# A change to a kernel

A Trainium2 kernel in raw Bass. Each change is traced through the code before it is run; then its result is given, and at the end why.

## The inputs

From the reference program:

~~~python
kernel_name = 'mk_rec_standalone_d1_rec_r8_ea7a4e'
_drawn_inputs = setup_inputs
def setup_inputs(seed: int=0):
    np.random.seed(seed)
    _w = jnp.asarray
    def _rec_inputs():
        import jax
        import jax.numpy as jnp
        _rk = jax.random.key(seed)
        r_input = -0.000520686 + 1.00062 * jax.random.normal(jax.random.fold_in(_rk, 1), (512, 64, 16), jnp.float32)
        return r_input
    r_input = _rec_inputs()
    def _L0_rec_setup():
        import jax, jax.numpy as jnp
        import numpy as np
        BATCH, FIELDS, EMBED = (256, 64, 16)
        LAYERS = [128, 128, 128]
        key = jax.random.key(seed)
        ks = jax.random.split(key, 7)
        inp = {'input': jax.random.normal(ks[0], (BATCH, FIELDS, EMBED), dtype=jnp.float32)}
        in_ch = [FIELDS * FIELDS, FIELDS * LAYERS[0], FIELDS * LAYERS[1]]
        for i, (cin, cout) in enumerate(zip(in_ch, LAYERS)):
            scale = 1.0 / np.sqrt(cin)
            inp[f'W{i}'] = jax.random.uniform(ks[1 + 2 * i], (cout, cin), jnp.float32, -scale, scale)
            inp[f'b{i}'] = jax.random.uniform(ks[2 + 2 * i], (cout,), jnp.float32, -scale, scale)
        return inp
    _L0_rec_all = _L0_rec_setup()
    _L0_rec_in = {k: v for k, v in _L0_rec_all.items() if k in ('W0', 'b0', 'W1', 'b1', 'W2', 'b2')}
    del _L0_rec_all
    return {'r_input': r_input, 'L0_rec_W0': _L0_rec_in['W0'], 'L0_rec_b0': _L0_rec_in['b0'], 'L0_rec_W1': _L0_rec_in['W1'], 'L0_rec_b1': _L0_rec_in['b1'], 'L0_rec_W2': _L0_rec_in['W2'], 'L0_rec_b2': _L0_rec_in['b2']}
def setup_inputs(seed=0):
    import zlib
    import numpy as np
    out = dict(_drawn_inputs(seed))
    spreads = {}
    factors = {}
    for name, (base, spread) in spreads.items():
        noise = np.random.default_rng([zlib.crc32(name.encode()), seed]).standard_normal(out[name].shape)
        drawn = base * np.exp(spread * noise) if base else spread * noise
        out[name] = jnp.asarray(drawn.astype(out[name].dtype))
    for name, factor in factors.items():
        out[name] = (out[name] * factor).astype(out[name].dtype)
    return out
~~~

## The kernel

This version passes the check below. Parts that the changes do not touch are left out, as marked.

~~~python
from contextlib import ExitStack
import concourse.bass as bass
from concourse import mybir
F32 = mybir.dt.float32
F32R = mybir.dt.float32r
ALU = mybir.AluOpType
ACT = mybir.ActivationFunctionType
AX = mybir.AxisListType
B, F, D = 512, 64, 16
O = 128
P = 128
L = 3
TILE_B = P // D
HALF = P // 2
HALF_B = TILE_B // 2
TILES = 4
GROUP = TILES * P
GROUP_B = TILES * TILE_B
GROUPS = B // GROUP_B
QUARTERS = 4
QG = GROUPS // QUARTERS
QB = B // QUARTERS
ZT = F // 4 + 1
ZLAST = F // 2
ZCOPIES = 3
UPPER_LOWER, LOWER_UPPER = slice(ZLAST, 2 * ZLAST), slice(2 * ZLAST, 3 * ZLAST)
ZSLOTS = 6
PARTED = tuple(range(1, 15, 2))
WHOLE = tuple(t for t in range(ZT - 1) if t not in PARTED)
PN = len(PARTED)
ZHSLOTS = 2
CF = 4
CHUNK = CF * O
CHUNKS = F // CF
YB = 4
HELPED = (1, 4, 7, 10, 13)
HN = len(HELPED)
SUMMED = tuple(c for c in range(CHUNKS) if c not in HELPED)
SCALED = (3, 9, 15)
SCALED_LAST = (3, 9, 12)
LAST_TILES = (GROUPS - 1) * TILES
HSLOTS = 3
POOL_STEPS = HN + 1
LAYER2_AT = 12
OWN_AT = 11
GRAM = HALF_B * F
QUARTER_PARTS = 8
W_PARTS = 8
QUARTER_AT = [CHUNKS + 2 + k for k in range(QUARTER_PARTS)]
LOWER_AT = 4
SUM_AT = 6
TURN_AT = LAYER2_AT + CHUNKS
LOWER_AFTER = 3
ROWS_AT = (34, 40, 46)
W2_AT = 14
W1_AHEAD = 2
W1_FIRST = 6
EARLY = slice(0, P)
LATER = slice(P, GROUP)
LSLOTS = 8
W2_LOAD_AT = [k * 3 // 2 for k in range(W_PARTS)]
LATER_AT = [3 + t * 11 // ZT for t in range(ZT)]
LATER_LEFT_PARTS_AT, LATER_LEFT_LOWER_AT = LATER_AT[-1] - 2, LATER_AT[-1] - 1
LATER_UPPER_AT = LATER_AT[-1] + 1
LATER_LOWER_AT = LATER_AT[-1] + 2
LATER_PRODUCTS = (6, (0, 1, 4, 3, 3))
AHEAD_AT = [9 + t * 46 // (ZT - 1) for t in range(ZT)]
LEFT_PARTS_AT = AHEAD_AT[-1] - 5
LEFT_LOWER_AT = AHEAD_AT[-1] - 4
SPLIT_AT = AHEAD_AT[-1] + 1
AHEAD_FIRST_AT = [24 + t * 31 // (ZT - 1) for t in range(ZT)]
LATER_PARTED_AT = [{t: LATER_AT[t] - k for t in PARTED} for k in (2, 1)]
PARTED_FIRST_AT = [{AHEAD_FIRST_AT[t] - k: t for t in PARTED} for k in (6, 4)]
PARTED_AT = [{AHEAD_AT[t] - k: t for t in PARTED} for k in (6, 4)]
PRODUCTS_FIRST_AT = ((0, 0, 0, 0, 0), (2, 1, 1, 1, 2), (2, 1, 2, 1, 2), (2, 0, 0, 0, 0))
PRODUCTS_AT = ((2, 1, 1, 1, 1), (1, 1, 1, 1, 1), (1, 1, 1, 1, 1), (1, 0, 0, 0, 0))
def zslot(t):
    return t % ZSLOTS
def layer2_at(n, j):
    return LAYER2_AT + 2 if n == 0 and j == 1 else LAYER2_AT
def last_in(t, slots):
    return max(range(t % slots, ZT, slots))
def cin_kernel(nc, x, w0, b0, w1, b1, w2, b2, out):
    with ExitStack() as ctx:
        def sb(name, shape, dt=F32):
            return ctx.enter_context(nc.sbuf_tensor(name, shape, dt))
        def ps(name, shape):
            return ctx.enter_context(nc.psum_tensor(name, shape, F32))
        def sem(name):
            return ctx.enter_context(nc.semaphore(name))
# ... lines 91 to 119 left out
        sums = sb("sums", [P, L, B])
        sums0, sums1 = sums[:, 0], sums[:, 1]
        sums2_from_1 = sums[:].rearrange("p l b -> p (l b)")[:, 2 * B - QB:]
        w1raw = w2t[:].rearrange("p f o -> p (f o)")
        w2raw = gram[:].rearrange("p f b -> p (f b)")
        zfirst = [prod[:, i] for i in range(HSLOTS)] + [acc[:, 0]]
        zflat = z[:].rearrange("p t n -> p (t n)")
        zlater = [zflat[:, k * (GROUP - P):(k + 1) * (GROUP - P)] for k in range(LSLOTS)]
        xraw = zflat[0:GROUP_B, 0:2 * F * D]
        w0raw, w0sum = w2raw[:, 0:F * F], w2raw[:, F * F:2 * F * F]
        zturned = zflat[:, ZSLOTS * GROUP - (ZT - 1) * P:]
        scratch = sums[:].rearrange("p l b -> p (l b)")
        xturned, zturned_left = scratch[:, 0:2 * F], scratch[:, 2 * F:2 * F + ZCOPIES * ZLAST]
        w0pair, w0pair_left = zturned, scratch[:, 4 * F:4 * F + ZCOPIES * ZLAST]
        outs = zflat[:, 0:(B // P) * L * O].rearrange(
            "p (r n) -> p r n", r=B // P)
        y = [ps(f"y{i}", [P, CHUNK]) for i in range(YB)]
        l0 = ps("l0", [P, GROUP])
        l2p = ps("l2p", [P, 2, CHUNK])
        xt = ps("xt", [P, TILES, F])
        l2 = xt[:].rearrange("p t f -> p (t f)")[:, 0:QB]
        w0_loaded = sem("w0_loaded")
        w1_loaded = sem("w1_loaded")
        w2_loaded = sem("w2_loaded")
        bias_loaded = sem("bias_loaded")
        ones_set = sem("ones_set")
        consts_made = sem("consts_made")
        ident_made = sem("ident_made")
        x_loaded = sem("x_loaded")
        x_turned = sem("x_turned")
        x_made = sem("x_made")
        xturned_made = sem("xturned_made")
        zturned_made = sem("zturned_made")
        w0sum_made = sem("w0sum_made")
        far_w0sum_made = sem("far_w0sum_made")
        w0pair_made = sem("w0pair_made")
        w1_turned = sem("w1_turned")
        w1_rest_loaded = sem("w1_rest_loaded")
        w1h_made = sem("w1h_made")
        w1l_made = sem("w1l_made")
        later_loaded = [sem(f"later_loaded{i}") for i in range(LSLOTS)]
        bias_made = sem("bias_made")
        prep_made = sem("prep_made")
        wh_made = sem("wh_made")
        w2_turned = sem("w2_turned")
# ... lines 165 to 177 left out
        early_turned = sem("early_turned")
# ... lines 179 to 194 left out
        l2_made = sem("l2_made")
        l2_used = sem("l2_used")
        sums_made = sem("sums_made")
        turned = sem("turned")
        outs_made = sem("outs_made")
        stored = sem("stored")
        W0_STEPS = -(-ZT // 4)
        def w0_bank(r):
            return r % YB
        def w0_uses(bank):
            return sum(w0_bank(r) == bank for r in range(W0_STEPS))
        def weights(to, r, rows):
            if r < W0_STEPS - 1:
                tiles = [t for t in PARTED if t // 4 == r]
                i, step = PARTED.index(tiles[0]), tiles[-1] - tiles[0] if len(tiles) > 1 else 1
                return to[:, i:i + len(tiles), :], y[w0_bank(r)][:].rearrange("p (t o) -> p t o", o=O)[
                    :, tiles[0] % 4:tiles[-1] % 4 + 1:step, :]
            return w0left[rows, :], y[w0_bank(r)][rows, 0:O]
        def z_rows(t):
            return P if t < ZT - 1 else ZCOPIES * ZLAST
        def in_last(tile):
            return isinstance(tile, int) and tile >= LAST_TILES
        def scaled_in(tile):
            return SCALED_LAST if in_last(tile) else SCALED
        def add_steps(scaled, upto):
            return sum(1 if c in scaled else CF for c in SUMMED if c <= upto)
        SN = add_steps(SCALED, CHUNKS)
        def added_before(tile):
            if in_last(tile):
                return SN * LAST_TILES + SN + add_steps(SCALED_LAST, CHUNKS) * (tile - LAST_TILES)
            return SN * tile + SN
        def added(tile, c):
            return added_before(tile) + add_steps(scaled_in(tile), c)
        def tile_added(tile):
            return added_before(tile + 1)
        def scaled_at(tile, c):
            before = len(SCALED) * tile
            if in_last(tile):
                before = len(SCALED) * LAST_TILES + len(SCALED_LAST) * (tile - LAST_TILES)
            return before + scaled_in(tile).index(c) + 1
        def x2_ready(tile):
            return tile + 3
        def layer2_ready(tile):
            return tile + 3
        def pool_at(tile, step):
            return POOL_STEPS * tile + (POOL_STEPS + 1 + step)
        FIRST, LAST = slice(0, TILES - 1), slice(TILES - 1, TILES)
        def columns(tiles):
            return slice(tiles.start * P, tiles.stop * P)
        def groups(engine, body):
            body(0, "first")
            for n in range(1, GROUPS - 1):
                body(n, "inner")
            body(GROUPS - 1, "last")
        block = ctx.enter_context(nc.Block())
        @block.sync
        def _(sp):
            def slot_free(n, t):
                if t in PARTED:
                    sp.wait_ge(zl_made, PN * n + PARTED.index(t) + 1)
                else:
                    sp.wait_ge(z_used, ZT * n + t + 1)
            def copies(t, to, cols, loaded):
                shift = 2 * t
                if t < ZT - 1:
                    for half in range(2):
                        sp.dma_start(to[half * F:(half + 1) * F, :],
                                     xg[shift + half:shift + half + F, cols]).then_inc(loaded, 16)
                else:
                    rows = z_rows(t)
                    sp.dma_start(to[0:rows, :], xg[shift:shift + rows, cols]).then_inc(loaded, 32)
            def first_front():
                sp.dma_start(b0c[:], b0.rearrange("(p a) -> p a", a=1)).then_inc(bias_loaded, 16)
                sp.dma_start(b2c[:], b2.rearrange("(p a) -> p a", a=1)).then_inc(bias_loaded, 16)
                sp.dma_start(b1r[:], b1.rearrange("(a o) -> a o", a=1).to_broadcast((P, O))).then_inc(bias_loaded, 16)
                sp.wait_ge(x_made, 1)
                sp.wait_ge(w1_loaded, 16 * W1_FIRST)
                for t in range(ZT):
                    if t >= LSLOTS:
                        slot_free(0, t - LSLOTS)
                    if t == 2:
                        sp.wait_ge(prep_made, W0_STEPS)
                    copies(t, zlater[t % LSLOTS], LATER, later_loaded[t % LSLOTS])
            def front(n):
                sp.wait_ge(z_made, ZT * n)
                sp.wait_ge(xt_made, n)
                for half in range(2):
                    sp.dma_start(xg[half * F:(half + 1) * F, :].rearrange("f (b d) -> f b d", d=D),
                                 x[n * GROUP_B:(n + 1) * GROUP_B].rearrange("b f d -> f b d")).then_inc(xg_loaded, 16)
                sp.wait_ge(xg_loaded, 32 * n)
                if n == 1:
                    sp.wait_ge(z_used, ZT)
                for t in range(ZT):
                    if t >= ZSLOTS:
                        slot_free(n, t - ZSLOTS)
                    elif n > 1:
                        slot_free(n - 1, last_in(t, ZSLOTS))
                    copies(t, z[:, zslot(t), :], slice(0, GROUP), b_loaded[zslot(t)])
            first_front()
            for n in range(1, GROUPS):
                front(n)
            for r in range(B // P):
                sp.wait_ge(outs_made, r + 1)
                sp.dma_start(out[r * P:(r + 1) * P, :], outs[:, r, :]).then_inc(stored, 16)
            sp.wait_ge(stored, 16 * (B // P))
        def zin(n, t):
            return zlater[t % LSLOTS] if n == 0 else z[:, zslot(t), :]
        def w0_block(half, first):
            rows = slice(first % F, first % F + F // 2) if half else slice(0, F)
            cols = slice(half * (F // 2), (half + 1) * (F // 2))
            to = half * F * (F // 2) + (first - half * (F // 2)) * (F // 2)
            to = w0sum[:, to:to + (rows.stop - rows.start) * (F // 2)]
            return (to.rearrange("o (r c) -> o r c", c=F // 2),
                    w0raw.rearrange("o (r c) -> o r c", c=F)[:, rows, cols],
                    w0raw.rearrange("o (c r) -> o r c", r=F)[:, rows, cols])
        def diagonals(of, offset, parts):
            of = of[:, offset:offset + F]
            return bass.AP(of.tensor, of.offset, [list(of.ap[0])] + parts)
        @block.gpsimd
        def _(pool):
            pool.sem_inc(pool_step, POOL_STEPS + 1)
            pool.sem_inc(x2_made, 2)
            nc.gpsimd.memset(ident[:], 0.0)
            nc.gpsimd.memset(own[:], 1.0).then_inc(ones_set, 1)
            pool.wait_ge(ones_set, 1)
            nc.gpsimd.affine_select(out=ident[:], in_=ident[:], compare_op=ALU.not_equal, fill=1.0, base=0,
                                    pattern=[[-1, P]], channel_multiplier=1).then_inc(ident_made, 1)
            nc.gpsimd.affine_select(out=own[:], in_=own[:], compare_op=ALU.is_ge, fill=0.0, base=0,
                                    pattern=[[-D, TILE_B]], channel_multiplier=1).then_inc(ones_set, 1)
            pool.wait_ge(ones_set, 2)
            nc.gpsimd.affine_select(out=own[:], in_=own[:], compare_op=ALU.is_ge, fill=0.0, base=D - 1,
                                    pattern=[[D, TILE_B]], channel_multiplier=-1).then_inc(consts_made, 1)
            def product(n, t):
                rows, to = z_rows(t), zin(n, t)
                cols = LATER if n == 0 else slice(0, GROUP)
                if n == 0:
                    pool.wait_ge(later_loaded[t % LSLOTS], 32 * (t // LSLOTS + 1))
                else:
                    of_group = len(range(zslot(t), ZT, ZSLOTS))
                    pool.wait_ge(b_loaded[zslot(t)], 32 * (of_group * (n - 1) + t // ZSLOTS + 1))
                nc.gpsimd.tensor_tensor(to[0:rows, :], to[0:rows, :], xg[0:rows, cols], ALU.mult).then_inc(z_made, 1)
            def add_products(tile, h):
                pool.wait_ge(prod_made, HN * tile + (HN + h + 1))
                pool.wait_ge(pool_step, pool_at(tile, h - 1))
                if h == 1:
                    pool.wait_ge(x2_made, x2_ready(tile - 1))
                    nc.gpsimd.tensor_tensor(pacc[:], prod[:, 0], prod[:, 1], ALU.add).then_inc(pool_step, 1)
                else:
                    nc.gpsimd.tensor_tensor(pacc[:], pacc[:], prod[:, h % HSLOTS], ALU.add).then_inc(pool_step, 1)
            def combine(tile, slot):
                pool.wait_ge(acc_step, tile_added(tile))
                pool.wait_ge(pool_step, pool_at(tile, HN - 1))
                nc.gpsimd.tensor_tensor(pacc[:], pacc[:], acc[:, slot], ALU.add).then_inc(pool_step, 1)
                pool.wait_ge(pool_step, pool_at(tile, HN))
                nc.gpsimd.tensor_tensor(pacc[:, 0:2], pacc[:, 0:2], pacc[:, 2:4], ALU.add).then_inc(pool_step, 1)
                pool.wait_ge(pool_step, pool_at(tile, HN + 1))
                pool.wait_ge(l2p_made, layer2_ready(tile - 2))
                nc.gpsimd.tensor_tensor(x2[:, slot], pacc[:, 0], pacc[:, 1], ALU.add).then_inc(x2_made, 1)
            def body(n, kind):
                ahead = iter(range(ZT))
                for j in range(TILES):
                    tile = n * TILES + j
                    def products(step):
                        if kind == "first" and j == 0:
                            for _ in range(LATER_PRODUCTS[1][step]):
                                product(0, next(later))
                        elif kind != "last":
                            for _ in range((PRODUCTS_FIRST_AT if kind == "first" else PRODUCTS_AT)[j][step]):
                                product(n + 1, next(ahead))
                    products(0)
                    if kind != "first" or j > 0:
                        combine(tile - 1, (j - 1) % 2)
                    for h in range(1, HN):
                        products(h)
                        add_products(tile, h)
            pool.wait_ge(w0_loaded, 16)
            to, a, b = w0_block(1, F)
            nc.gpsimd.tensor_tensor(to, a, b, ALU.add).then_inc(far_w0sum_made, 1)
            later = iter(range(ZT))
            for _ in range(LATER_PRODUCTS[0]):
                product(0, next(later))
            groups(pool, body)
        @block.scalar
        def _(act):
            act.sem_inc(l2p_used, 1)
            act.sem_inc(l2_used, 1)
            act.sem_inc(prod_made, HN)
            for half in range(2):
                act.dma_start(xraw[:, half * F * D:(half + 1) * F * D],
                              x[0:GROUP_B].rearrange("b f d -> b (f d)")).then_inc(x_loaded, 16)
            act.dma_start(w0raw, w0).then_inc(w0_loaded, 16)
            for k in range(W_PARTS):
                part = slice(k * F * O // W_PARTS, (k + 1) * F * O // W_PARTS)
                act.dma_start(w1raw[:, part], w1[:, part]).then_inc(w1_loaded if k < W1_FIRST else w1_rest_loaded, 16)
            def part_upper(n, t):
                i = PN * n + PARTED.index(t)
                cols = LATER if n == 0 else slice(0, GROUP)
                act.wait_ge(z_made, ZT * n + t + 1)
                if i >= ZHSLOTS:
                    before = i - ZHSLOTS
                    act.wait_ge(z_used, ZT * (before // PN) + PARTED[before % PN] + 1)
                nc.scalar.copy(zh[:, i % ZHSLOTS, cols], zin(n, t)).then_inc(zh_made, 1)
            def left_parts(n):
                t = ZT - 1
                rows = slice(0, z_rows(t))
                cols = LATER if n == 0 else slice(0, GROUP)
                act.wait_ge(z_made, ZT * n + t + 1)
                if n > 0:
                    act.wait_ge(z_used, ZT * n)
                nc.scalar.copy(zleft[rows, cols], zin(n, t)[rows, :]).then_inc(left_made, 1)
            def fields(n, tiles, first):
                act.wait_ge(xt_made, n + 1)
                if not first:
                    act.wait_ge(acc_step, tile_added((n - 1) * TILES + (tiles.stop - 1)))
                    act.wait_ge(prod_made, HN * TILES * n - HN * TILES + HN * (tiles.stop + 1))
                    act.wait_ge(bd_made, TILES * n - TILES + tiles.stop)
                nc.scalar.copy(x0t[:, tiles, :], xt[:, tiles, :]).then_inc(x0t_made, 1)
            def upper(n, tiles):
                cols = columns(tiles)
                if n == 0:
                    cols = EARLY if tiles == FIRST else LATER
                    act.wait_ge(*((early_l0_made, 1) if tiles == FIRST else (z_used, ZT)))
                elif tiles == FIRST:
                    act.wait_ge(z_used, ZT * n + ZT)
                else:
                    act.wait_ge(x1l_made, 2 * n + 1)
                    act.wait_ge(y_made, CHUNKS * TILES * n)
                nc.scalar.activation(x1h[:, cols], l0[:, cols], ACT.Identity, bias=b0c[:, 0:1]).then_inc(x1h_made, 1)
            def layer2_out(tile, to):
                act.wait_ge(l2p_made, layer2_ready(tile))
                nc.scalar.copy(gram[:, :, bass.ds(to, TILE_B)].rearrange("p f (k b) -> p f k b", k=2),
                               l2p[:, :, 0:GRAM].rearrange("p k (b f) -> p f k b", f=F))
                nc.scalar.copy(sums1[:, bass.ds(tile * TILE_B, TILE_B)].rearrange("p (k b) -> p k b", k=2),
                               l2p[:, :, GRAM:GRAM + HALF_B]).then_inc(l2p_used, 1)
            def quarter_out(q):
                act.wait_ge(l2_made, q)
                nc.scalar.activation(sums2_from_1[:, bass.ds(q * QB, QB)], l2, ACT.Identity,
                                     bias=b2d[:, 0:1]).then_inc(l2_used, 1)
            def row_out(r):
                act.wait_ge(turned, r + 1)
                nc.scalar.copy(outs[:, r, :], l0[:, 0:L * O]).then_inc(outs_made, 1)
            def w2_out(c):
                act.wait_ge(w2_turned, c + 1)
                nc.scalar.copy(w2t[:, CF * c:CF * c + CF, :], l2p[:, c % 2, :].rearrange("p (f o) -> p f o", o=O)) \
                    .then_inc(w2_kept, 1)
            def w1_upper(k):
                act.wait_ge(w1_turned, k + 1)
                nc.scalar.copy(w1h[:, k, :], l2p[:, k % 2, :]).then_inc(w1h_made, 1)
            def load_w2(k):
                part = slice(k * F * O // W_PARTS, (k + 1) * F * O // W_PARTS)
                act.dma_start(w2raw[:, part], w2[:, part]).then_inc(w2_loaded, 16)
            def body(n, kind):
                act.wait_ge(x0t_made, 2 * n + 1)
# ... lines 448 to 491 left out
            def scale(tile, j, c):
                act.wait_ge(y_made, CHUNKS * tile + c + 1)
                for k in range(CF):
                    f = CF * c + k
                    of = y[c % YB][:, k * O:(k + 1) * O]
                    last = nc.scalar.activation(of, of, ACT.Copy, scale=x0t[:, j, f:f + 1])
                last.then_inc(y_scaled, 1)
            def multiply(tile, j, c):
                h = HELPED.index(c)
                act.wait_ge(y_made, CHUNKS * tile + c + 1)
                before = h - HSLOTS if h >= HSLOTS else max(range(h, HN, HSLOTS))
                act.wait_ge(pool_step, pool_at(tile, max(before, 1) - (POOL_STEPS if h < HSLOTS else 0)))
                for k in range(CF):
                    f = CF * c + k
                    last = nc.scalar.activation(prod[:, h % HSLOTS, k, :], y[c % YB][:, k * O:(k + 1) * O],
                                                ACT.Copy, scale=x0t[:, j, f:f + 1])
                last.then_inc(prod_made, 1)
            act.wait_ge(xturned_made, 1)
            for tiles in (FIRST, LAST):
                fields(0, tiles, True)
            for i in range(W0_STEPS):
                act.wait_ge(early_turned, i + 1)
                if i < W0_STEPS - 1:
                    nc.scalar.copy(zfirst[i].rearrange("p t c -> p (t c)"), l2p[:, i % 2, :]).then_inc(early_z_made, 1)
                else:
                    rows = slice(0, z_rows(ZT - 1))
                    nc.scalar.copy(zleft[rows, EARLY], l2p[rows, i % 2, EARLY]).then_inc(early_left_made, 1)
            act.wait_ge(w0sum_made, 3)
            act.wait_ge(far_w0sum_made, 1)
            for r in range(W0_STEPS):
                if r < W0_STEPS - 1:
                    near = diagonals(w0sum, 8 * r * (F // 2), [[F // 2, 8], [F * F // 2, 2], [F // 2 + 1, F // 2]])
                    to = w0pair[:, 8 * r * F:8 * (r + 1) * F].rearrange("p (s h i) -> p s h i", h=2, i=F // 2)
                else:
                    near = diagonals(w0sum, F // 2 * (F // 2), [[0, ZCOPIES], [F // 2 + 1, F // 2]])
                    to = w0pair_left.rearrange("p (k i) -> p k i", i=ZLAST)
                nc.scalar.copy(to, near).then_inc(w0pair_made, 1)
            for r in range(W0_STEPS):
                act.wait_ge(prep_made, r + 1)
                if r < W0_STEPS - 1:
                    for t in range(4 * r, 4 * r + 4):
                        if t in WHOLE:
                            nc.scalar.copy(w0t[:, WHOLE.index(t), :], y[w0_bank(r)][:, t % 4 * O:(t % 4 + 1) * O])
                part, of = weights(w0h, r, slice(0, z_rows(ZT - 1)))
                nc.scalar.copy(part, of).then_inc(wh_made, 1)
            for k in range(W1_AHEAD):
                w1_upper(k)
            act.wait_ge(bias_made, 1)
            upper(0, FIRST)
            groups(act, body)
            layer2_out(GROUPS * TILES - 1, (QG * TILES - 1) * TILE_B)
            quarter_out(QUARTERS)
            row_out(B // P - 1)
        @block.vector
        def _(dve):
            dve.sem_inc(acc_step, SN)
            def part_lower(n, t):
                i = PN * n + PARTED.index(t)
                cols = LATER if n == 0 else slice(0, GROUP)
                dve.wait_ge(zh_made, i + 1)
                nc.vector.tensor_tensor(zl[:, i % ZHSLOTS, cols], zin(n, t),
                                        zh[:, i % ZHSLOTS, cols].bitcast(F32), ALU.subtract).then_inc(zl_made, 1)
            def left_lower(n):
                dve.wait_ge(left_made, n + 1)
                cols = LATER if n == 0 else slice(0, GROUP)
                part = zleft[LOWER_UPPER, cols]
                nc.vector.tensor_tensor(part, zin(n, ZT - 1)[LOWER_UPPER, :], part.bitcast(F32),
                                        ALU.subtract).then_inc(left_lowered, 1)
            def own_rows(tile, j):
                dve.wait_ge(l2p_made, layer2_ready(tile - 2))
                dve.wait_ge(own_made, 1)
                shape = [P, HALF_B, F]
                nc.vector.tensor_tensor(bd[:, j % 2, 0:GRAM].rearrange("p (b f) -> p b f", f=F),
                                        x0t[:, j, :].unsqueeze(1).to_broadcast(shape),
                                        own_half[:].unsqueeze(2).to_broadcast(shape), ALU.mult).then_inc(bd_made, 1)
            def lower(n, tiles):
                dve.wait_ge(x1h_made, 2 * n + (1 if tiles == FIRST else 2))
                cols = columns(tiles)
                if n == 0:
                    cols = EARLY if tiles == FIRST else LATER
                nc.vector.scalar_tensor_tensor(out=x1l[:, cols], in0=l0[:, cols], scalar=b0c[:, 0:1],
                                               in1=x1h[:, cols].bitcast(F32), op0=ALU.add,
                                               op1=ALU.subtract).then_inc(x1l_made, 1)
            def sum_elements(n):
                to = sums0[:, bass.ds(n * GROUP_B, GROUP_B)]
                nc.vector.tensor_reduce(to, l0[:].rearrange("p (b d) -> p b d", d=D), AX.X,
                                        ALU.add).then_inc(l0_used, 1)
            def add_fields(tile, j, c):
                m = SUMMED.index(c)
                if m == 0:
                    dve.wait_ge(x2_made, x2_ready(tile - 2))
                if c in scaled_in(tile):
                    dve.wait_ge(y_scaled, scaled_at(tile, c))
                    dve.wait_ge(acc_step, added(tile, SUMMED[m - 1]))
                    to = acc[:, j % 2].rearrange("p k o -> p (k o)")
                    nc.vector.tensor_tensor(to, y[c % YB][:], to, ALU.add).then_inc(acc_step, 1)
                    return
                dve.wait_ge(y_made, CHUNKS * tile + c + 1)
                after_scaled = m > 0 and SUMMED[m - 1] in scaled_in(tile)
                for k in range(CF):
                    f = CF * c + k
                    to, of = acc[:, j % 2, k, :], y[c % YB][:, k * O:(k + 1) * O]
                    if after_scaled and k == 0:
                        dve.wait_ge(acc_step, added(tile, SUMMED[m - 1]))
                    elif m > 0 and not after_scaled and k % 2 == 0:
                        dve.wait_ge(acc_step, added(tile, SUMMED[m - 1]) + (k + 2 - CF))
                    if m == 0 and k > 0:
                        ins = nc.vector.tensor_scalar(to, of, x0t[:, j, f:f + 1], None, ALU.mult)
                    else:
                        ins = nc.vector.scalar_tensor_tensor(out=to, in0=of, scalar=x0t[:, j, f:f + 1],
                                                             in1=b1r[:] if m == 0 else to,
                                                             op0=ALU.mult, op1=ALU.add)
                    ins.then_inc(acc_step, 1)
            def w1_lower(k):
                dve.wait_ge(w1h_made, k + 1)
                nc.vector.tensor_tensor(w1l[:, k, :], l2p[:, k % 2, :], w1h[:, k, :].bitcast(F32),
                                        ALU.subtract).then_inc(w1l_made, 1)
            def body(n, kind):
                dve.wait_ge(x0t_made, 2 * n + 1)
                for e in range(TILES * CHUNKS):
# ... lines 612 to 614 left out
                    if e == LOWER_AT and kind != "first":
                        lower(n, LAST)
                    if e == SUM_AT and kind != "first":
                        sum_elements(n)
                    if e == SUM_AT and kind == "last":
                        dve.wait_ge(l0_used, GROUPS)
                        nc.vector.tensor_scalar(sums0, sums0, b0d[:, 0:1], None, ALU.add).then_inc(sums_made, 1)
                    if e == CHUNKS * (TILES - 1):
                        dve.wait_ge(x0t_made, 2 * n + 2)
                    if c in SUMMED:
                        add_fields(n * TILES + j, j, c)
                    if c == OWN_AT:
                        own_rows(n * TILES + j, j)
                    if kind == "first":
                        for t in PARTED:
                            if LATER_PARTED_AT[1][t] == e:
                                part_lower(0, t)
                        if e in PARTED_FIRST_AT[1]:
                            part_lower(1, PARTED_FIRST_AT[1][e])
                    if kind == "inner" and e in PARTED_AT[1]:
                        part_lower(n + 1, PARTED_AT[1][e])
                    if kind == "first" and e == LATER_LEFT_LOWER_AT:
                        left_lower(0)
                    if kind == "first" and e == LATER_LOWER_AT:
                        lower(0, LAST)
                        sum_elements(0)
                    if e == LEFT_LOWER_AT and kind != "last":
                        left_lower(n + 1)
                    if e == SPLIT_AT + LOWER_AFTER and kind != "last":
                        lower(n + 1, FIRST)
            dve.wait_ge(consts_made, 1)
            for slot in range(2):
                nc.vector.tensor_tensor(bd[:, slot, GRAM:GRAM + HALF_B], own[:, 0:HALF_B], own[:, HALF_B:TILE_B], ALU.add)
            nc.vector.tensor_tensor(own_half[:], own[:, 0:HALF_B], own[:, HALF_B:TILE_B], ALU.add).then_inc(own_made, 1)
            dve.wait_ge(x_turned, 1)
            nc.vector.tensor_copy(xg[:], l0[:]).then_inc(x_made, 1)
            dve.wait_ge(xt_made, 1)
            nc.vector.tensor_copy(xturned.rearrange("p (k f) -> p k f", k=2),
                                  xt[:, 0, :].unsqueeze(1).to_broadcast([P, 2, F])).then_inc(xturned_made, 1)
            dve.wait_ge(xturned_made, 1)
            half = F // 4
            for k in range(2):
                of = xturned[:, k * half:k * half + F]
                moved = bass.AP(of.tensor, of.offset, [list(of.ap[0]), [1, half], [1, F]])
                nc.vector.tensor_tensor(
                    zturned[:, k * half * F:(k + 1) * half * F].rearrange("p (s i) -> p s i", i=F), moved,
                    xturned[:, 0:F].unsqueeze(1).to_broadcast([P, half, F]), ALU.mult).then_inc(zturned_made, 1)
            shape = [P, ZCOPIES, ZLAST]
            nc.vector.tensor_tensor(zturned_left.rearrange("p (k i) -> p k i", i=ZLAST),
                                    xturned[:, ZLAST:2 * ZLAST].unsqueeze(1).to_broadcast(shape),
                                    xturned[:, 0:ZLAST].unsqueeze(1).to_broadcast(shape),
                                    ALU.mult).then_inc(zturned_made, 1)
            dve.wait_ge(w0_loaded, 16)
            for half in range(2):
                to, a, b = w0_block(half, half * (F // 2))
                nc.vector.tensor_tensor(to, a, b, ALU.add).then_inc(w0sum_made, 1)
            dve.wait_ge(w0sum_made, 2)
            nc.vector.tensor_copy(diagonals(w0sum, 0, [[F * F // 2, 2], [F // 2 + 1, F // 2]]),
                                  diagonals(w0raw, 0, [[(F + 1) * (F // 2), 2], [F + 1, F // 2]])).then_inc(w0sum_made, 1)
            dve.wait_ge(bias_loaded, 48)
            nc.vector.tensor_scalar(b0d[:], b0c[:], float(D), None, ALU.mult)
            nc.vector.tensor_scalar(b2d[:], b2c[:], float(D), None, ALU.mult).then_inc(bias_made, 1)
            dve.wait_ge(early_left_made, 1)
            part = zleft[LOWER_UPPER, EARLY]
            nc.vector.tensor_tensor(part, l2p[LOWER_UPPER, (W0_STEPS - 1) % 2, EARLY], part.bitcast(F32),
                                    ALU.subtract).then_inc(early_left_lowered, 1)
            for r in range(W0_STEPS):
                dve.wait_ge(wh_made, r + 1)
                part, of = weights(w0l, r, UPPER_LOWER)
                whole, _ = weights(w0h, r, UPPER_LOWER)
                nc.vector.tensor_tensor(part, of, whole.bitcast(F32), ALU.subtract).then_inc(y_used[w0_bank(r)], 1)
            for k in range(W1_AHEAD):
                w1_lower(k)
# ... lines 688 to 691 left out
            dve.wait_ge(acc_step, tile_added(tile))
            nc.vector.tensor_tensor(acc[:, slot], acc[:, slot], pacc[:], ALU.add).then_inc(acc_step, 1)
            dve.wait_ge(acc_step, tile_added(tile) + 1)
            dve.wait_ge(l2p_made, layer2_ready(tile - 2))
            nc.vector.tensor_reduce(x2[:, slot], acc[:, slot].rearrange("p k o -> p o k"), AX.X,
                                    ALU.add).then_inc(x2_made, 1)
        @block.tensor
        def _(pe):
            pe.sem_inc(l2p_made, 2)
            def by_parts(to, xh, xl, wh, wl, first, last, x_stationary):
                for k, (a, b) in enumerate(((xh, wh), (xh, wl), (xl, wh))):
                    stationary, moving = (a, b) if x_stationary else (b, a)
                    ins = nc.tensor.matmul(to, stationary, moving, start=(first and k == 0), stop=(last and k == 2))
                return ins
            def layer0(n, t):
# ... lines 707 to 720 left out
                pe.wait_ge(z_made, ZT * n + t + 1)
                nc.tensor.matmul(l0[:, cols], w0t[:, WHOLE.index(t), :], zin(n, t), start=(t == 0),
                                 stop=False).then_inc(z_used, 1)
            def early_turn(i):
                pe.wait_ge(zturned_made, min(i // 2, 2) + 1)
                if i >= 2:
                    pe.wait_ge(early_z_made, i - 1)
                for t in range(4 * i, min(4 * i + 4, ZT)):
                    rows, at = z_rows(t), (t % 4) * P
                    of = zturned[:, t * P:(t + 1) * P] if t < ZT - 1 else zturned_left
                    last = nc.tensor.transpose(l2p[0:rows, i % 2, at:at + P], of, ident[:])
                last.then_inc(early_turned, 1)
            def turn_w0(r):
                if r >= YB:
                    pe.wait_ge(y_used[w0_bank(r)], 1)
                pe.wait_ge(w0pair_made, r + 1)
                for t in range(4 * r, min(4 * r + 4, ZT)):
                    of = w0pair[:, t * P:(t + 1) * P] if t < ZT - 1 else w0pair_left
                    last = nc.tensor.transpose(y[w0_bank(r)][0:z_rows(t), (t % 4) * O:(t % 4 + 1) * O], of, ident[:])
                last.then_inc(prep_made, 1)
            def turn_w1(k):
                if k == 0:
                    pe.wait_ge(w1_loaded, 16 * W1_FIRST)
                    pe.wait_ge(w1_rest_loaded, 16 * (W_PARTS - W1_FIRST))
                    pe.wait_ge(early_left_lowered, 1)
                    pe.wait_ge(early_z_made, W0_STEPS - 1)
                if k >= 2:
                    pe.wait_ge(w1l_made, k - 1)
                for i in range(CF):
                    last = nc.tensor.transpose(l2p[:, k % 2, i * O:(i + 1) * O],
                                               w1raw.rearrange("o (h f) -> o f h", f=F)[:, CF * k + i, :], ident[:])
                last.then_inc(w1_turned, 1)
            def early_layer0():
# ... lines 754 to 765 left out
                rows = z_rows(ZT - 1)
                pe.wait_ge(y_used[w0_bank(W0_STEPS - 1)], w0_uses(w0_bank(W0_STEPS - 1)))
                pe.wait_ge(early_left_lowered, 1)
                nc.tensor.matmul(l0[:, EARLY], w0left[0:rows, :], zleft[0:rows, EARLY], start=False,
                                 stop=True).then_inc(early_l0_made, 1)
            def turn_fields():
                for j in range(TILES):
                    last = nc.tensor.transpose(xt[:, j, :], xg[0:F, j * P:(j + 1) * P], ident[0:F, 0:F])
                last.then_inc(xt_made, 1)
            def turn_row(r):
                pe.wait_ge(sums_made, 1)
                pe.wait_ge(l2_used, r + 2)
                if r > 0:
                    pe.wait_ge(outs_made, r)
                for k in range(L):
                    last = nc.tensor.transpose(l0[:, k * O:(k + 1) * O], sums[:, k, r * P:(r + 1) * P], ident[:])
                last.then_inc(turned, 1)
            def turn_w2(c):
                if c >= 2:
                    pe.wait_ge(w2_kept, c - 1)
                else:
                    pe.wait_ge(w1l_made, CHUNKS)
                for k in range(CF):
                    last = nc.tensor.transpose(l2p[:, c % 2, k * O:(k + 1) * O],
                                               w2raw.rearrange("o (h f) -> o f h", f=F)[:, CF * c + k, :], ident[:])
                last.then_inc(w2_turned, 1)
            def quarter(q, part, fields_kept):
                if part == 0:
                    pe.wait_ge(l2p_used, q * (QG * TILES) + 1)
                    pe.wait_ge(x0t_made, fields_kept)
                each = F // QUARTER_PARTS
                for f in range(part * each, (part + 1) * each):
                    last = nc.tensor.matmul(l2, w2t[:, f, :], gram[:, f, :], start=(f == 0), stop=(f == F - 1))
                if part == QUARTER_PARTS - 1:
                    last.then_inc(l2_made, 1)
            def layer2(tile, slot):
                pe.wait_ge(x2_made, x2_ready(tile))
                pe.wait_ge(bd_made, tile + 1)
                pe.wait_ge(l2p_used, tile + 1)
                for k in range(2):
                    half = slice(k * HALF, (k + 1) * HALF)
                    last = nc.tensor.matmul(l2p[:, k, 0:GRAM + HALF_B], x2[half, slot], bd[half, slot, :],
                                            start=True, stop=True)
                last.then_inc(l2p_made, 1)
            def chunk(tile, j, c):
                before, late = (c - YB) % CHUNKS, c < YB
                if before in HELPED:
                    value = HN * tile + (HN + HELPED.index(before) + 1) - (HN if late else 0)
                    pe.wait_ge(prod_made, value)
                else:
                    pe.wait_ge(acc_step, added(tile - 1 if late else tile, before))
                cols = slice(j * P, (j + 1) * P)
                by_parts(y[c % YB][:], x1h[:, cols], x1l[:, cols], w1h[:, c, :], w1l[:, c, :],
                         True, True, True).then_inc(y_made, 1)
            pe.wait_ge(ident_made, 1)
            pe.wait_ge(x_loaded, 32)
            for d in range(D):
                last = nc.tensor.transpose(l0[:].rearrange("p (b d) -> p d b", d=D)[:, d, :],
                                           xraw[:, d:d + D * (2 * F - 1) + 1:D], ident[0:GROUP_B, 0:GROUP_B])
            last.then_inc(x_turned, 1)
            pe.wait_ge(x_made, 1)
            turn_fields()
# ... lines 828 to 836 left out
            def body(n, kind):
                for e in range(TILES * CHUNKS):
# ... lines 839 to 853 left out
                    if kind == "first" and W2_AT <= e < W2_AT + CHUNKS:
                        if e == W2_AT:
                            pe.wait_ge(w2_loaded, 16 * W_PARTS)
                        turn_w2(e - W2_AT)
                    if c == layer2_at(n, j) and (kind != "first" or j > 0):
# ... lines 859 to 881 left out
_INS = ["r_input", "L0_rec_W0", "L0_rec_b0", "L0_rec_W1", "L0_rec_b1", "L0_rec_W2", "L0_rec_b2"]
_OUTS = [((B, L * O), "float32")]
def kernel(**inputs):
# ... lines 885 to 890 left out
    for name in _INS:
        a = _np.ascontiguousarray(inputs[name])
        arrays[f"in_{name}_dram"] = a
        args.append(nc.dram_tensor(f"in_{name}_dram", a.shape, _mybir.dt.from_np(a.dtype), kind="ExternalInput").ap())
    for i, (shape, dtype) in enumerate(_OUTS):
        dt = _mybir.dt.from_np(_np.dtype(dtype))
        args.append(nc.dram_tensor(f"out_{i}_dram", shape, dt, kind="ExternalOutput").ap())
# ... lines 898 to 902 left out
~~~

## The check

Each version is built for the chip and then run in the instruction-level simulator with its race detector on. The run must end, and the outputs must be finite and agree with the reference within bounds. A version can fail by a data race, a semaphore race, a deadlock, NaN or inf, wrong values, a read of memory that it has not written, or a refusal by the build. The simulator fills memory that was never written with NaN and refuses most reads of bytes that still belong to an earlier tile. The race detector takes semaphore waits and drains, with what follows from them, as order. Queue order serves between TensorE's matmuls and transposes, except in the row-tile case below; on another engine it does not order a compute instruction's write after an earlier compute instruction's read, whatever the distance. It also counts as data races, when nothing orders them, two engines on one PSUM bank and 32-partition quadrant, reads included; two matmuls from different row tiles of one tiling mode into one bank and quadrant; and two Pool instructions in which different Q7 cores both read or both write the same 16 partitions, the cores being counted from each operand's start partition. A wait on an engine's compute instruction covers its earlier compute instructions. Most reads of SBUF or PSUM bytes last written under another tensor's name are refused, padding included.

## Change 1, to the kernel above

~~~diff
--- before.py
+++ after.py
@@ -50,9 +50,10 @@
 LOWER_AT = 4
 SUM_AT = 6
 TURN_AT = LAYER2_AT + CHUNKS
-LOWER_AFTER = 3
+LOWER_AFTER = 2
 ROWS_AT = (34, 40, 46)
 W2_AT = 14
+PAIR_SHIFTS = 8
 W1_AHEAD = 2
 W1_FIRST = 6
 EARLY = slice(0, P)
@@ -62,7 +63,7 @@
 LATER_AT = [3 + t * 11 // ZT for t in range(ZT)]
 LATER_LEFT_PARTS_AT, LATER_LEFT_LOWER_AT = LATER_AT[-1] - 2, LATER_AT[-1] - 1
 LATER_UPPER_AT = LATER_AT[-1] + 1
-LATER_LOWER_AT = LATER_AT[-1] + 2
+LATER_LOWER_AT = LATER_AT[-1] + 1
 LATER_PRODUCTS = (6, (0, 1, 4, 3, 3))
 AHEAD_AT = [9 + t * 46 // (ZT - 1) for t in range(ZT)]
 LEFT_PARTS_AT = AHEAD_AT[-1] - 5
@@ -126,7 +127,7 @@
         zflat = z[:].rearrange("p t n -> p (t n)")
         zlater = [zflat[:, k * (GROUP - P):(k + 1) * (GROUP - P)] for k in range(LSLOTS)]
         xraw = zflat[0:GROUP_B, 0:2 * F * D]
-        w0raw, w0sum = w2raw[:, 0:F * F], w2raw[:, F * F:2 * F * F]
+        w0raw = w2raw[:, 0:F * F]
         zturned = zflat[:, ZSLOTS * GROUP - (ZT - 1) * P:]
         scratch = sums[:].rearrange("p l b -> p (l b)")
         xturned, zturned_left = scratch[:, 0:2 * F], scratch[:, 2 * F:2 * F + ZCOPIES * ZLAST]
@@ -150,8 +151,8 @@
         x_made = sem("x_made")
         xturned_made = sem("xturned_made")
         zturned_made = sem("zturned_made")
-        w0sum_made = sem("w0sum_made")
-        far_w0sum_made = sem("far_w0sum_made")
+        w0_spare_set = sem("w0_spare_set")
+        pair_step = sem("pair_step")
         w0pair_made = sem("w0pair_made")
         w1_turned = sem("w1_turned")
         w1_rest_loaded = sem("w1_rest_loaded")
@@ -267,6 +268,10 @@
                 sp.dma_start(b0c[:], b0.rearrange("(p a) -> p a", a=1)).then_inc(bias_loaded, 16)
                 sp.dma_start(b2c[:], b2.rearrange("(p a) -> p a", a=1)).then_inc(bias_loaded, 16)
                 sp.dma_start(b1r[:], b1.rearrange("(a o) -> a o", a=1).to_broadcast((P, O))).then_inc(bias_loaded, 16)
+                sp.wait_ge(x_turned, 1)
+                for k in range(W_PARTS):
+                    part = slice(k * F * O // W_PARTS, (k + 1) * F * O // W_PARTS)
+                    sp.dma_start(w1raw[:, part], w1[:, part]).then_inc(w1_loaded if k < W1_FIRST else w1_rest_loaded, 16)
                 sp.wait_ge(x_made, 1)
                 sp.wait_ge(w1_loaded, 16 * W1_FIRST)
                 for t in range(ZT):
@@ -299,22 +304,12 @@
             sp.wait_ge(stored, 16 * (B // P))
         def zin(n, t):
             return zlater[t % LSLOTS] if n == 0 else z[:, zslot(t), :]
-        def w0_block(half, first):
-            rows = slice(first % F, first % F + F // 2) if half else slice(0, F)
-            cols = slice(half * (F // 2), (half + 1) * (F // 2))
-            to = half * F * (F // 2) + (first - half * (F // 2)) * (F // 2)
-            to = w0sum[:, to:to + (rows.stop - rows.start) * (F // 2)]
-            return (to.rearrange("o (r c) -> o r c", c=F // 2),
-                    w0raw.rearrange("o (r c) -> o r c", c=F)[:, rows, cols],
-                    w0raw.rearrange("o (c r) -> o r c", r=F)[:, rows, cols])
-        def diagonals(of, offset, parts):
-            of = of[:, offset:offset + F]
-            return bass.AP(of.tensor, of.offset, [list(of.ap[0])] + parts)
         @block.gpsimd
         def _(pool):
             pool.sem_inc(pool_step, POOL_STEPS + 1)
             pool.sem_inc(x2_made, 2)
             nc.gpsimd.memset(ident[:], 0.0)
+            nc.gpsimd.memset(w2raw[:, F * F:2 * F * F], 0.0).then_inc(w0_spare_set, 1)
             nc.gpsimd.memset(own[:], 1.0).then_inc(ones_set, 1)
             pool.wait_ge(ones_set, 1)
             nc.gpsimd.affine_select(out=ident[:], in_=ident[:], compare_op=ALU.not_equal, fill=1.0, base=0,
@@ -368,8 +363,6 @@
                         products(h)
                         add_products(tile, h)
             pool.wait_ge(w0_loaded, 16)
-            to, a, b = w0_block(1, F)
-            nc.gpsimd.tensor_tensor(to, a, b, ALU.add).then_inc(far_w0sum_made, 1)
             later = iter(range(ZT))
             for _ in range(LATER_PRODUCTS[0]):
                 product(0, next(later))
@@ -383,9 +376,6 @@
                 act.dma_start(xraw[:, half * F * D:(half + 1) * F * D],
                               x[0:GROUP_B].rearrange("b f d -> b (f d)")).then_inc(x_loaded, 16)
             act.dma_start(w0raw, w0).then_inc(w0_loaded, 16)
-            for k in range(W_PARTS):
-                part = slice(k * F * O // W_PARTS, (k + 1) * F * O // W_PARTS)
-                act.dma_start(w1raw[:, part], w1[:, part]).then_inc(w1_loaded if k < W1_FIRST else w1_rest_loaded, 16)
             def part_upper(n, t):
                 i = PN * n + PARTED.index(t)
                 cols = LATER if n == 0 else slice(0, GROUP)
@@ -516,16 +506,6 @@
                 else:
                     rows = slice(0, z_rows(ZT - 1))
                     nc.scalar.copy(zleft[rows, EARLY], l2p[rows, i % 2, EARLY]).then_inc(early_left_made, 1)
-            act.wait_ge(w0sum_made, 3)
-            act.wait_ge(far_w0sum_made, 1)
-            for r in range(W0_STEPS):
-                if r < W0_STEPS - 1:
-                    near = diagonals(w0sum, 8 * r * (F // 2), [[F // 2, 8], [F * F // 2, 2], [F // 2 + 1, F // 2]])
-                    to = w0pair[:, 8 * r * F:8 * (r + 1) * F].rearrange("p (s h i) -> p s h i", h=2, i=F // 2)
-                else:
-                    near = diagonals(w0sum, F // 2 * (F // 2), [[0, ZCOPIES], [F // 2 + 1, F // 2]])
-                    to = w0pair_left.rearrange("p (k i) -> p k i", i=ZLAST)
-                nc.scalar.copy(to, near).then_inc(w0pair_made, 1)
             for r in range(W0_STEPS):
                 act.wait_ge(prep_made, r + 1)
                 if r < W0_STEPS - 1:
@@ -534,10 +514,10 @@
                             nc.scalar.copy(w0t[:, WHOLE.index(t), :], y[w0_bank(r)][:, t % 4 * O:(t % 4 + 1) * O])
                 part, of = weights(w0h, r, slice(0, z_rows(ZT - 1)))
                 nc.scalar.copy(part, of).then_inc(wh_made, 1)
+            act.wait_ge(bias_made, 1)
+            upper(0, FIRST)
             for k in range(W1_AHEAD):
                 w1_upper(k)
-            act.wait_ge(bias_made, 1)
-            upper(0, FIRST)
             groups(act, body)
             layer2_out(GROUPS * TILES - 1, (QG * TILES - 1) * TILE_B)
             quarter_out(QUARTERS)
@@ -621,6 +601,8 @@
                         nc.vector.tensor_scalar(sums0, sums0, b0d[:, 0:1], None, ALU.add).then_inc(sums_made, 1)
                     if e == CHUNKS * (TILES - 1):
                         dve.wait_ge(x0t_made, 2 * n + 2)
+                    if kind == "first" and e == LATER_LEFT_LOWER_AT:
+                        left_lower(0)
                     if c in SUMMED:
                         add_fields(n * TILES + j, j, c)
                     if c == OWN_AT:
@@ -633,8 +615,6 @@
                             part_lower(1, PARTED_FIRST_AT[1][e])
                     if kind == "inner" and e in PARTED_AT[1]:
                         part_lower(n + 1, PARTED_AT[1][e])
-                    if kind == "first" and e == LATER_LEFT_LOWER_AT:
-                        left_lower(0)
                     if kind == "first" and e == LATER_LOWER_AT:
                         lower(0, LAST)
                         sum_elements(0)
@@ -665,12 +645,39 @@
                                     xturned[:, 0:ZLAST].unsqueeze(1).to_broadcast(shape),
                                     ALU.mult).then_inc(zturned_made, 1)
             dve.wait_ge(w0_loaded, 16)
-            for half in range(2):
-                to, a, b = w0_block(half, half * (F // 2))
-                nc.vector.tensor_tensor(to, a, b, ALU.add).then_inc(w0sum_made, 1)
-            dve.wait_ge(w0sum_made, 2)
-            nc.vector.tensor_copy(diagonals(w0sum, 0, [[F * F // 2, 2], [F // 2 + 1, F // 2]]),
-                                  diagonals(w0raw, 0, [[(F + 1) * (F // 2), 2], [F + 1, F // 2]])).then_inc(w0sum_made, 1)
+            dve.wait_ge(w0_spare_set, 1)
+            half, steps = F // 2, 0
+            def at(of, offset, *parts):
+                of = of[:, offset:offset + half]
+                return bass.AP(of.tensor, of.offset, [list(of.ap[0])] + [list(p) for p in parts])
+            def add_pairs(to, a, b):
+                nonlocal steps
+                if steps:
+                    dve.wait_ge(pair_step, steps)
+                nc.vector.tensor_tensor(to, a, b, ALU.add).then_inc(pair_step, 1)
+                steps += 1
+            for r in range(W0_STEPS - 1):
+                s0, n = PAIR_SHIFTS * r, PAIR_SHIFTS
+                dve.wait_ge(early_turned, r + 1)
+                add_pairs(at(w0pair, F * s0 + half, [F, n], [1, half]),
+                          at(w0raw, (F + 1) * half + F * s0, [F, n], [F + 1, half]),
+                          at(w0raw, (F + 1) * half + s0, [1, n], [F + 1, half]))
+                add_pairs(at(w0pair, F + (F - 1) * s0, [F - 1, n], [1, half - 1]),
+                          at(w0raw, F - s0, [-1, n], [F + 1, half - 1]),
+                          at(w2raw, F * F - F * s0, [-F, n], [F + 1, half - 1]))
+                add_pairs(at(w0pair, F * s0, [F, n], [1, half]),
+                          at(w0raw, F * s0, [F, n], [F + 1, half]),
+                          at(w0raw, s0, [1, n], [F + 1, half]))
+                if r == 0:
+                    dve.wait_ge(pair_step, steps)
+                    nc.vector.tensor_copy(w0pair[:, 0:F], w0raw[:, 0:F * F:F + 1])
+                dve.wait_ge(pair_step, steps)
+                nc.vector.engine_nop().then_inc(w0pair_made, 1)
+            add_pairs(w0pair_left.rearrange("p (k i) -> p k i", i=ZLAST),
+                      at(w0raw, F * half, [0, ZCOPIES], [F + 1, half]),
+                      at(w0raw, half, [0, ZCOPIES], [F + 1, half]))
+            dve.wait_ge(pair_step, steps)
+            nc.vector.engine_nop().then_inc(w0pair_made, 1)
             dve.wait_ge(bias_loaded, 48)
             nc.vector.tensor_scalar(b0d[:], b0c[:], float(D), None, ALU.mult)
             nc.vector.tensor_scalar(b2d[:], b2c[:], float(D), None, ALU.mult).then_inc(bias_made, 1)
~~~

### Trace

1. Hunks in diff order.
- `LOWER_AFTER` 3 to 2, `PAIR_SHIFTS = 8`, and `LATER_LOWER_AT` one step earlier: DVE `lower` and `sum_elements` placement (x1l, l0, sums0).
- `w0sum` is dropped. The semaphores `w0sum_made` and `far_w0sum_made` give way to `w0_spare_set` and `pair_step`.
- The w1 loads move from the ACT queue to SP, behind `x_turned`.
- `w0_block` and `diagonals` are removed.
- Pool gains a memset of `w2raw[:, 4096:8192]` and loses its share of w0sum.
- ACT loses the w0pair copies and their waits. `upper(0, FIRST)` moves ahead of `w1_upper`.
- DVE `left_lower(0)` moves ahead of `add_fields` in the same step.
- DVE now builds `w0pair` and `w0pair_left` directly from w0raw.

2. Moved `lower`. `AHEAD_AT[-1]` = 9+46 = 55, so `SPLIT_AT` = 56 and `lower(n+1, FIRST)` falls at e = 58. Does it overwrite x1l columns 0 to 383 while PE still reads them? Tiles 0 to 2 end at chunk e = 47. At e = 57, c = 9 is in `SCALED`, and `dve.wait_ge(y_scaled, ...)` follows an ACT wait on that later chunk. PE order therefore covers chunk 47, which closes the question. `LATER_AT[-1]` = 3+176//17 = 13, so `lower(0, LAST)` is at e = 14. It waits for `x1h_made` 2, and `upper(0, LAST)` waits for `z_used` 17. Its exact call on ACT lies in omitted lines.

3. `left_lower(0)` sits at e = 12, before chunk 12's addition. Could this close a cycle? It needs `left_made` 1, hence `z_made` 17. Pool's counts are 6+0+1+4+3+3 = 17, and the final three follow `add_products(0, 3)`, which needs helped chunk 10. Chunk 10 needs `acc_step` of chunk 6. The load of t = 16 needs `z_used` 9, and layer0 t = 8 is scheduled at 3+88//17 = 8. Slot t = 15 needs `zl_made` 4, where t = 7 is lowered at e = 6. Nothing here requires DVE's step 12, so there is no cycle in the printed lines.

4. The w1 loads. SP waits for `x_turned`, which PE increments after transposing xraw. That wait does not depend on w1. The bytes are w2t's, through `w1raw`, and `turn_w1(0)` still waits for both counts, 96 and 32. Reading is guarded as before.

5. The Pool memset writes `w2raw` columns 4096 to 8191, and DVE waits for `w0_spare_set` 1. Which bytes does the second addition read? Its base is 4096-64*s0, with steps -64 and 65. For s = 0, i = 30 it reads 4096+1950 = 6046. For s = 31, i = 0 it reads 2112, inside w0raw, which `w0_loaded` covers. Every byte is written before it is read.

6. The new DVE loop writes `w0pair`, and `w0pair, w0pair_left = zturned, ...` makes it the same bytes as `zturned`, still the source of PE's `early_turn`. Formerly ACT had passed all five `early_turned` counts before its copies began; that protection went with the removed block. The replacement is `dve.wait_ge(early_turned, r + 1)`, one block per trip. `early_turn(i)` reads `zturned[:, t*P:(t+1)*P]` for t = 4i to 4i+3: columns 512i to 512i+511. So for trip r the writes may reach only column 512r+511.

7. First addition, r = 0: offset 32, steps [64, 8], [1, 32]. Its last column is 32+448+31 = 511, inside block 0. Third addition: its last column is 448+31 = 479, also inside.

8. Second addition, r = 0: `at(w0pair, F + (F - 1) * s0, [F - 1, n], [1, half - 1])` is offset 64, steps [63, 8], [1, 31]. Its last row begins at 64+441 = 505 and ends at 535. Row k = 6 ends at 64+378+30 = 472. So shift 7 spills into columns 512 to 535, the head of block 1. The third addition of trip 1 later replaces the spill, so final pair values need not suffer from it. What remains is the access to zturned.

9. Does anything order `early_turn(1)` before that write? That turn starts with t = 4, columns 512 to 639, which contain the spill. DVE has waited for `early_turned` 1, `w0_loaded`, `w0_spare_set` and `pair_step` 1. The count of 1 comes from the end of `early_turn(0)` and covers only earlier PE instructions. `early_turn(1)` waits for `zturned_made` 1 and no later DVE step. The calls are in omitted lines, but each call increments once, and ACT consumes the results in ascending i, so count 1 belongs to i = 0. The read and the write are unordered. The Trainium skill's architecture page says the engines run in parallel and synchronize only through semaphores.

10. Middle trip, r = 1: s0 = 8, offset 64+504 = 568, last row 568+441 = 1009, end 1039. This passes 1023 into block 2 with only `early_turned` 2 awaited, and `early_turn(2)` may be reading from 1024. For r = 2 the offset is 1072 and the end 1543, beyond 1535. Last trip, r = 3: offset 1576, end 1576+441+30 = 2047, exactly the buffer's end. Three of four trips have the fault; there is no access out of bounds.

11. Remaining places. The diagonal copy `w0raw[:, 0:F * F:F + 1]` has 64 elements and precedes an `engine_nop` on the same engine. `w0pair_made` reaches 5, matching `turn_w0`. `upper(0, FIRST)` ahead of `w1_upper` needs `early_l0_made`; the order of PE's turns against `early_layer0` is in omitted lines, so nothing is inferred. The operands are fp32 SBUF views with partition in dim 0, and the elementwise shapes match.

12. Ranking. The spill in step 8 occurs in prep, ahead of all group work, and has no ordering on any schedule, since the detector counts only semaphore-derived order. The possible deadlock concern about omitted lines is weaker and later. The forecast is a data race on zturned columns 512 to 535, between DVE's second addition of trip 0 and PE's `early_turn(1)`.

Verdict before the run: it fails with a data race (chance of passing: 5 in 100).

### Result

The version failed with a data race.

~~~text
RaceCondition: Single-core race (core 0)
WRITE(z) without proper synchronization with prior op READ(z) which is PE instruction #25, but this WRITE is only synchronized with PE instructions through #24.
Prior Instruction I-11347 :  PE Matmult wait:S[zturned_made]>=1 out=[dt.float32@l2p_set+512:[[1024, 128], [1, 128]]] in=[dt.float32@ident_set:[[128, 128], [1, 128]], dt.float32@z_set+1536:[[3072, 128], [1, 128]]] start_tensor_calc=True stop_tensor_calc=True is_transpose=True tile_size=(128, 128) tile_position=(0, 0) 
Current Instruction I-6698 : DVE TensorTensor wait:S[pair_step]>=1 out=[dt.float32@z_set+1088:[[3072, 128], [63, 8], [1, 31]]] in=[dt.float32@gram_set+64:[[8192, 128], [-1, 8], [65, 31]], dt.float32@gram_set+4096:[[8192, 128], [-64, 8], [65, 31]]] op=AluOpType.add  update:S[pair_step]++1
~~~

## Trying a fix

Steps 8 to 10 found this. The DVE write at z_set+1088 is `zturned` column 64; the PE read at z_set+1536 is column 512, instruction #25, while waits cover PE only through #24. Trips 0 to 2 must wait for one further `early_turned` count.

~~~diff
--- before.py
+++ after.py
@@ -659,5 +659,5 @@
             for r in range(W0_STEPS - 1):
                 s0, n = PAIR_SHIFTS * r, PAIR_SHIFTS
-                dve.wait_ge(early_turned, r + 1)
+                dve.wait_ge(early_turned, min(r + 2, W0_STEPS - 1))
                 add_pairs(at(w0pair, F * s0 + half, [F, n], [1, half]),
                           at(w0raw, (F + 1) * half + F * s0, [F, n], [F + 1, half]),
~~~

Trips 0 to 3 now wait for counts 2, 3, 4 and 4, so the spills into blocks 1 to 3 follow the turns that read them, and the next trip's third addition replaces them. The early turns need only `zturned_made` and ACT's `early_z_made`, neither behind this loop; the old ACT code already awaited all five turns before making pairs. The moved `upper(0, FIRST)` could still meet a problem in left-out PE lines, a smaller risk. Chance of passing: 88 in 100.

The patched version passed the check.

The run confirms that the one raised wait closes the race and that the change's other hunks pass beside it; no hunk was tested alone, and nothing was run on a chip. The try read what the early turns need from the printed `early_turn`, but their calls, with whatever PE does between them, are in left-out lines; that the higher count causes no deadlock there rests on this run. The patch cures the fault and keeps the block-by-block build. The first additions of trips 0 to 2 now wait for one turn more than they need; a second wait just before the second addition would keep that overlap.

## Why change 1 failed

The check decides the case: between engines, only waits and drains, with what follows from them, count as order. Before the change, ACT's awaits of all five `early_turned` counts stood ahead of its first pair copy and protected these lines.

A chip is exposed too: the Trainium skill's architecture page calls unsynced concurrent access a real hazard, and PE could transpose pair sums instead of products.

The trace in hindsight. Step 8 decided it by taking the narrower addition to its last element; step 9 followed the waits and found none, and step 10 counted the same spill on three of four trips, of which the message names only trip 0.

Step 12 is false where it says the detector "counts only semaphore-derived order": the check also takes drains, and queue order between TensorE instructions. The finding stands without it.

Step 9 inferred the order of the turns, whose calls are in left-out lines; the message's #24 and #25 agree with it, since 16 transposes of x, 4 of the fields and 4 of `early_turn(0)` make 24. Steps 2 and 3 also leaned on left-out lines, while step 11 named some and inferred nothing from them. The patched version keeps the hunks of steps 2 and 3 and the moved `upper(0, FIRST)` and passes, so the deadlock that step 12 ranked second did not occur.

To carry over. When a producer starts overwriting a buffer block by block while another engine still reads it, compute the last element of every strided write, not only of the full-width ones, against the block whose release was awaited.
